# A change to a kernel

A Trainium2 kernel in raw Bass for eight cores. Each change is traced through the code before it is run; then its result is given, and at the end why.

## The inputs

From the reference program:

~~~python
kernel_name = 'mk_seq_postln_d1_jaxref_2048_572356'
def setup_inputs(seed: int = 0):
    np.random.seed(seed)
    _w = jnp.asarray
    def _L0_attn_setup():
        import jax, jax.numpy as jnp
        import numpy as np
        D_MODEL = 2048
        NHEAD = 16
        LN_EPS = 1e-05
        key = jax.random.key(seed)
        ks = jax.random.split(key, 6)
        scale = 1.0 / np.sqrt(D_MODEL)
        return {'x': jax.random.normal(ks[0], (4, 4096, D_MODEL), dtype=jnp.float32), 'Wq': jax.random.normal(ks[1], (D_MODEL, D_MODEL), dtype=jnp.float32) * scale, 'Wv': jax.random.normal(ks[2], (D_MODEL, D_MODEL), dtype=jnp.float32) * scale, 'Wg': jax.random.normal(ks[3], (D_MODEL, D_MODEL), dtype=jnp.float32) * scale, 'Wo': jax.random.normal(ks[4], (D_MODEL, D_MODEL), dtype=jnp.float32) * scale, 'beta': jnp.full((NHEAD,), -0.2, dtype=jnp.float32), 'ln_g': jnp.ones((D_MODEL,), dtype=jnp.float32), 'ln_b': jnp.zeros((D_MODEL,), dtype=jnp.float32)}
    _L0_attn_in = _L0_attn_setup()
    def _L0_ffn_setup():
        import jax, jax.numpy as jnp
        import numpy as np
        HIDDEN = 2048
        INTER = 8192
        BATCH, LOCAL_SEQ = (2, 4096)
        key = jax.random.key(seed)
        k1, k2, k3 = jax.random.split(key, 3)
        h_shard = jax.random.normal(k1, (BATCH, LOCAL_SEQ, HIDDEN), dtype=jnp.float32)
        w_gate_up = jax.random.normal(k2, (2 * INTER, HIDDEN), dtype=jnp.float32) * 0.02
        w_down = jax.random.normal(k3, (HIDDEN, INTER), dtype=jnp.float32) * 0.02
        return {'h_shard': h_shard, 'w_gate_up': w_gate_up, 'w_down': w_down}
    _L0_ffn_in = _L0_ffn_setup()
    _d = {
        "L0_attn_x": _L0_attn_in["x"],
        "L0_attn_Wq": _L0_attn_in["Wq"],
        "L0_attn_Wv": _L0_attn_in["Wv"],
        "L0_attn_Wg": _L0_attn_in["Wg"],
        "L0_attn_Wo": _L0_attn_in["Wo"],
        "L0_attn_beta": _L0_attn_in["beta"],
        "L0_attn_ln_g": _L0_attn_in["ln_g"],
        "L0_attn_ln_b": _L0_attn_in["ln_b"],
        "L0_ffn_w_gate_up": _L0_ffn_in["w_gate_up"],
        "L0_ffn_w_down": _L0_ffn_in["w_down"],
    }
    _x0 = _d["L0_attn_x"]
    _d["L0_attn_x"] = jax.random.normal(jax.random.fold_in(jax.random.key(seed), 1), (4, 2048, 2048), dtype=_x0.dtype)
    del _x0
    return _d
~~~

## The kernel

This version passes the check below. Parts that the changes do not touch are left out, as marked.

~~~python
import contextlib
import numpy as np
import concourse.bass as bass
import concourse.mybir as mybir
from concourse.bass_utils import run_bass_kernel_spmd
F32 = mybir.dt.float32
BF16 = mybir.dt.bfloat16
AF = mybir.ActivationFunctionType
ALU = mybir.AluOpType
AX = mybir.AxisListType
AP = bass.AP
D = 2048
TOK = 1024
INTER = 8192
H = 16
KT = D // 128
NCH = TOK // 128
NT = 512
NPAIR = INTER // 128
WP = 8
NW = NPAIR // WP
EPS = 1e-5
NWARM = 14
NPAN = 3 * KT - 12
RING = 8
GURING = 3
NPL = 2
WRING = 5
KB = 1024
BLOCKS = [(0, 2), (2, 7), (7, 16)]
SIDE0 = [[], [(2, 3), (3, 5), (5, 7)], [(7, 9), (9, 11), (11, 13), (13, 15), (15, 16)]]
PANELS = [4, 2, 1]
def sum_count(b, side, g):
    return g // 2 + 1 + 4 * side if b == 0 else 12 + 24 * (b - 1) + 8 * side + g + 1
def bank_of(g):
    return g % 6
def panel_slot(i):
    return i % RING
def panel_count(i):
    return i // RING + 1
def unit_of(u):
    return u % NPL, u // NPL
def prods(j):
    return 7 * (j - NPL + 1)
def wd_count(m):
    return 32 * (m // 8) + 8 * (m % 8 // 2) + 8
def wd_home(m):
    return (m % WRING, m // WRING + 1) if m < 8 * NW - 3 else (WRING + m - (8 * NW - 3), 1)
def last_bank(i):
    return (5 + i) % 8
def last_pieces(ci):
    whole = [(n * 512, 512, n) for n in range(4)]
    return whole if ci < NCH - 1 else whole[:3] + [(1536, 256, 3), (1792, 256, 3)]
ROW_CUTS = (0, 640, 1216, D)
def build_program():
    nc = bass.Bass("TRN2", target_bir_lowering=False)
    dram = lambda n, sh: nc.dram_tensor(n, sh, F32, kind="ExternalInput").ap()
# ... lines 58 to 64 left out
    wo = dram("wo", [128, KT * D])
    wgu = dram("wgu", [NPAIR * 128, 2 * KT * 128])
    wd = dram("wd", [NW * 4 * 128, WP * 512])
    beta16 = dram("beta16", [1, H])
    lng_col = dram("lng_col", [128, KT])
    lnb_col = dram("lnb_col", [128, KT])
    ln1_row = nc.dram_tensor("ln1_row", [2, TOK], F32).ap()
    out_loc = nc.dram_tensor("out_loc", [TOK, D], F32, kind="ExternalOutput").ap()
    es = contextlib.ExitStack()
    sem = lambda n: es.enter_context(nc.semaphore(n))
    small = lambda n, sh, dt: es.enter_context(nc.sbuf_tensor(n, sh, dt))
    arena = small("arena", [128, 192 * KB // 4], F32)
    base = nc.sbuf_base - 192 * KB
    RA, RB, RC, RD = base, base + 32 * KB, base + 64 * KB, base + 128 * KB
    at = lambda n, sh, dt, off: nc.alloc_sbuf_tensor_at(n, sh, dt, offset=off)
    act = at("act", [128, NCH * D], BF16, RA)
    x_f = at("x_f", [128, 2 * TOK], F32, RA)
    w_f = at("w_f", [128, 2 * 512], F32, RA + 8 * KB)
    xT = at("xT", [128, KT * TOK], BF16, RB)
    gu = at("gu", [128, GURING * 2 * D], BF16, RB)
    t1 = at("t1", [128, 2 * D], BF16, RB + 24 * KB)
    wo_s = at("wo_s", [128, KT * D], BF16, RC)
    xcar = at("xcar", [128, NCH * D], BF16, RC + 32 * KB)
    nsum = at("nsum", [128, 2 * 3072], BF16, RC)
    hbuf = at("hbuf", [128, WP * TOK], BF16, RC + 12 * KB)
    wd_s = at("wd_s", [128, WRING * 4 * 512], BF16, RC + 28 * KB)
    t6 = at("t6", [128, 2 * D], BF16, RC + 48 * KB)
    t7 = at("t7", [128, 2 * D], BF16, RC + 56 * KB)
    ring = at("ring", [128, RING * KT * 128], BF16, RD)
    part = [at("part01", [128, 16 * NT], F32, RD + 32 * KB), at("part2", [128, 8 * NT], F32, RC)]
    ring2 = at("ring2", [128, KT * 512], BF16, RC + 16 * KB)
    gate = at("gate", [128, 8 * TOK], BF16, RD + 32 * KB)
    st = at("st", [128, TOK], F32, RD + 48 * KB)
    sq = at("sq", [128, TOK], F32, RD + 52 * KB)
    s1 = at("s1", [128, TOK], F32, RD + 56 * KB)
    s2 = at("s2", [128, TOK], F32, RD + 60 * KB)
    acc = at("acc", [128, NCH * D], F32, RD)
    atmp = small("atmp", [128, 2 * TOK], F32)
    abase = nc.sbuf_base - 8 * KB
    xb = at("xb", [128, 2 * D], BF16, abase)
    xsq = at("xsq", [128, 256], F32, abase)
    sil = small("sil", [128, 2 * NT], F32)
    tmp = at("tmp", [128, 6 * NT], F32, abase)
    warm = at("warm", [128, NT], BF16, nc.sbuf_base - 4 * KB)
    wr = at("wr", [128, 128], F32, nc.sbuf_base - 4 * KB)
    sbase = nc.sbuf_base - 4 * KB
    red = at("red", [128, 64], F32, sbase)
    gat = at("gat", [32, 4 * 64], F32, sbase + 256)
    tot = at("tot", [32, 64], F32, sbase + 1280)
    lnm = at("lnm", [32, 64], F32, sbase + 1536)
    lnv = at("lnv", [32, 64], F32, sbase + 1792)
    lns = at("lns", [32, 64], F32, sbase + 2048)
    lnt = at("lnt", [32, 64], F32, sbase + 2304)
    junk = at("junk", [128, 2 * NT], F32, nc.sbuf_base - 4 * KB)
    lng = small("lng", [128, KT], F32)
    lnb = small("lnb", [128, KT], F32)
    lam = small("lam", [128, H], F32)
    ll = small("ll", [128, H], F32)
    cfl = small("cfl", [128, 1], F32)
    rcol = small("rcol", [128, NCH], F32)
    wred = small("wred", [128, NCH * H], BF16)
    x0s = small("x0s", [128, KT], BF16)
    ecol = small("ecol", [128, H * KT], BF16)
    epsc = small("epsc", [128, 1], F32)
    bns = small("bns", [128, 2 * 24], F32)
    mv = small("mv", [128, 2 * 2], F32)
    rn = small("rn", [128, 2 * 2], F32)
    fs = small("fs", [128, 2 * 16], F32)
    fm = small("fm", [128, 2 * 2], F32)
    fv = small("fv", [128, 2], F32)
    fe = small("fe", [128, 2], F32)
    fr = small("fr", [128, 2 * 2], F32)
    P = [es.enter_context(nc.psum_tensor(f"p{i}", [128, 512], F32)) for i in range(8)]
    def act_k(k, n2=None):
        if n2 is None:
            return AP(act, k * 128, [[NCH * D, 128], [D, NCH], [1, 128]])
        return AP(act, n2 * 4 * D + k * 128, [[NCH * D, 128], [D, 4], [1, 128]])
    def as_chunks(t, width, off, n):
        return AP(t, off, [[width, 128], [128, n], [1, 128]])
    d_small = sem("d_small")
    d_h = [sem(f"d_h{k}") for k in range(2)]
    d_st = [[sem(f"d_st{b}_{i}") for i in range(len(p))] for b, p in enumerate(SIDE0)]
    d_ws = [[[sem(f"d_w{b}_{e}_{i}") for i in range(4 // PANELS[b])] for e in (1, 2)] for b in range(3)]
    d_ring = [sem(f"d_ring{i}") for i in range(RING)]
    d_car, d_wo = sem("d_car"), sem("d_wo")
    d_gat, d_lnw, d_lnb = sem("d_gat"), sem("d_lnw"), sem("d_lnb")
    d_xr = [sem(f"d_xr{i}") for i in range(NCH)]
    d_tr = [sem(f"d_tr{i}") for i in range(NCH)]
    d_gu = [sem(f"d_gu{i}") for i in range(GURING)]
    d_wd = [sem(f"d_wd{i}") for i in range(WRING + 3)]
    d_out = sem("d_out")
    s_st, s_grp, s_z, s_wo = sem("s_st"), sem("s_grp"), sem("s_z"), sem("s_wo")
    s_gate, s_up, s_dn, s_prod = sem("s_gate"), sem("s_up"), sem("s_dn"), sem("s_prod")
    s_k, s_ts, s_ws = sem("s_k"), sem("s_ts"), sem("s_ws")
    s_d45, s_c21, s_d12, s_c12 = sem("s_d45"), sem("s_c21"), sem("s_d12"), sem("s_c12")
    s_c11, s_c22 = sem("s_c11"), sem("s_c22")
    s_iota, s_fsc = sem("s_iota"), sem("s_fsc")
    s_castw, s_pact, s_table = sem("s_castw"), sem("s_pact"), sem("s_table")
    s_lam, s_ll, s_wexp, s_qev, s_col = sem("s_lam"), sem("s_ll"), sem("s_wexp"), sem("s_qev"), sem("s_col")
    s_sq, s_std, s_aff, s_gsil = sem("s_sq"), sem("s_std"), sem("s_aff"), sem("s_gsil")
    s_std2, s_xb, s_fsil = sem("s_std2"), sem("s_xb"), sem("s_fsil")
    s_fsq, s_fstd, s_on2 = sem("s_fsq"), sem("s_fstd"), sem("s_on2")
    s_warm, s_castx, s_pdve = sem("s_warm"), sem("s_cast"), sem("s_pdve")
    s_x0, s_wmul, s_wred, s_e, s_scan = sem("s_x0"), sem("s_wmul"), sem("s_wred"), sem("s_e"), sem("s_scan")
    s_y, s_s1, s_s2, s_msq, s_var = sem("s_y"), sem("s_s1"), sem("s_s2"), sem("s_msq"), sem("s_var")
    s_trn, s_red, s_tot, s_mean = sem("s_trn"), sem("s_red"), sem("s_tot"), sem("s_mean")
    s_rstd, s_ln1, s_ar, s_a, s_y2 = sem("s_rstd"), sem("s_ln1"), sem("s_ar"), sem("s_a"), sem("s_y2")
    s_lnt = sem("s_lnt")
    s_wev, s_bn, s_mv, s_rs2, s_nm2 = sem("s_wev"), sem("s_bn"), sem("s_mv"), sem("s_rs2"), sem("s_nm2")
    s_accn, s_fh, s_dacc = sem("s_accn"), sem("s_fh"), sem("s_dacc")
    s_fsum, s_fmean, s_fvar, s_fsq5 = sem("s_fsum"), sem("s_fmean"), sem("s_fvar"), sem("s_fsq5")
    s_frs, s_fnm, s_on1 = sem("s_frs"), sem("s_fnm"), sem("s_on1")
    def part_of(side, g):
        t = part[side // 2]
        return t, (8 if side == 2 else 16) * NT, (8 * (side % 2) + g) * NT
    def temp(q, i):
        o = (3 * (q % 2) + i) * NT
        return tmp[:, o:o + NT]
    def half_tok(t, off, row, n):
        return AP(t, off, [[NCH * D if t is act else 2 * D, 128], [row, 4], [1, n]])
    def raw(j, block):
        o = (j % GURING) * 2 * D + block * 1024
        return gu[:, o:o + 1024]
    def wsum(j, i):
        o = (j % 2) * 3072 + i * 1024
        return nsum[:, o:o + 1024]
    def h_at(j, n2):
        o = (j % WP) * TOK + n2 * NT
        return hbuf[:, o:o + NT]
    blk = es.enter_context(nc.Block())
    @blk.sync
    def _(sy):
        for k in range(2):
            sy.dma_start(x_f[:, k * TOK:(k + 1) * TOK], x_t[:, k * TOK:(k + 1) * TOK]).then_inc(d_h[k], 16)
        sy.wait_ge(s_st, 64)
        sy.dma_start(lam[:, :], AP(beta16.tensor, 0, [[0, 128], [1, H]])).then_inc(d_small, 16)
        sy.dma_start(cfl[:, :], AP(cflag.tensor, 0, [[0, 128], [1, 1]])).then_inc(d_small, 16)
        sy.dma_start(lng[:, :], lng_col).then_inc(d_small, 16)
        sy.dma_start(lnb[:, :], lnb_col).then_inc(d_small, 16)
        sy.wait_ge(s_red, 2)
        for e in range(2):
            sy.dma_start(gat[:, e * 64:(e + 1) * 64], red[32 * e:32 * e + 32, :]).then_inc(d_gat, 16)
        sy.wait_ge(s_lnt, 1)
        sy.dma_start(AP(ln1_row.tensor, 0, [[32, 32], [TOK, 2], [1, 32]]),
                     AP(lnt, 0, [[64, 32], [32, 2], [1, 32]])).then_inc(d_lnw, 16)
        sy.wait_ge(d_lnw, 16)
        for t1, e in ((s2, 1), (s1, 0)):
            sy.dma_start(t1[:, :], AP(ln1_row.tensor, e * TOK, [[0, 128], [1, TOK]])).then_inc(d_lnb, 16)
        for ci in (2, 3, 0, 1, 4, 5, 6, 7):
            if ci < 4:
                sy.wait_ge(s_grp, {2: 60, 3: 64, 0: 68, 1: 72}[ci])
            elif ci == 4:
                sy.wait_ge(s_y2, 12)
            elif ci == 5:
                sy.wait_ge(s_y2, 16)
            sy.dma_start(acc[:, ci * D:(ci + 1) * D],
                         x_loc[ci * 128:(ci + 1) * 128, :]).then_inc(d_xr[ci], 16)
        for c in range(NCH):
            sy.wait_ge(s_wo, 4 * (c + 1))
            sy.wait_ge(s_xb, c + 1)
            sy.dma_start_transpose(AP(act, c * D, [[NCH * D, 128], [128, KT], [1, 128]]),
                                   xb[:, (c % 2) * D:(c % 2 + 1) * D]).then_inc(d_tr[c], 16)
        for ci in range(NCH):
            for e in range(2):
                sy.wait_ge(s_on1, 2 * ci + e + 1)
                sy.dma_start(out_loc[ci * 128:(ci + 1) * 128, ROW_CUTS[e]:ROW_CUTS[e + 1]],
                             acc[:, ci * D + ROW_CUTS[e]:ci * D + ROW_CUTS[e + 1]]).then_inc(d_out, 16)
        sy.wait_ge(d_out, 16 * 3 * NCH)
    @blk.gpsimd
    def _(g):
        def startup(b, i):
            k0, k1 = SIDE0[b][i]
            g.dma_start(xT[:, k0 * TOK:k1 * TOK], x_t[:, k0 * TOK:k1 * TOK]).then_inc(d_st[b][i], 16)
            g.dma_start(ring[:, k0 * 512:k1 * 512], wq0[:, k0 * 512:k1 * 512]).then_inc(d_st[b][i], 16)
        def other_side(b, side, i):
            k0, k1 = BLOCKS[b]
            n = PANELS[b] * (k1 - k0) * 128
            o = k0 * 512 + i * n
            dst = ring[:, KT * 512 + o:KT * 512 + o + n] if side == 1 else ring2[:, o:o + n]
            src = wq12[:, (side - 1) * KT * 512 + o:(side - 1) * KT * 512 + o + n]
            g.dma_start(dst, src).then_inc(d_ws[b][side - 1][i], 16)
        def panel(i):
            s = panel_slot(i)
            if i >= 8:
                g.wait_ge(s_grp, 2 * (i - 8) + 2)
            else:
                g.wait_ge(s_st, 56 if i < 4 else 64)
            g.dma_start(ring[:, s * D:(s + 1) * D],
                        wpan[i * 128:(i + 1) * 128, :]).then_inc(d_ring[s], 16)
        def carry(c):
            g.dma_start(xcar[:, c * D:(c + 1) * D],
                        x_car[c * 128:(c + 1) * 128, :]).then_inc(d_car, 16)
        for b in range(3):
            for i in range(len(SIDE0[b])):
                startup(b, i)
            for side in (1, 2):
                for i in range(4 // PANELS[b]):
                    other_side(b, side, i)
            if b == 0:
                g.iota(rcol[:, :], [[-128, NCH]], base=TOK - 1, channel_multiplier=-1,
                       allow_small_or_imprecise_dtypes=True)
                g.memset(epsc[:, :], EPS).then_inc(s_iota, 1)
        g.memset(fs[:, :], 0.0).then_inc(s_fsc, 1)
        g.wait_ge(s_fsc, 1)
        for m in range(2):
            g.memset(fs[:, m * 16 + 15:m * 16 + 16], EPS * D * D).then_inc(s_fsc, 1)
        for i in range(4):
            panel(i)
        for c in range(NCH):
            carry(c)
        panel(4)
        for i in range(5, NPAN):
            panel(i)
            if i % 2 == 1:
                k = (i - 5) // 2
                if k == 0:
                    g.wait_ge(s_pdve, sum_count(2, 2, 7))
                if k == 8:
                    g.wait_ge(s_z, 2)
                g.dma_start(wo_s[:, k * D:(k + 1) * D], wo[:, k * D:(k + 1) * D]).then_inc(d_wo, 16)
        g.wait_ge(s_grp, 72)
        def pair(j):
            if GURING <= j < GURING + NPL:
                g.wait_ge(s_up, NPL + j - GURING + 1)
            elif j >= GURING + NPL:
                g.wait_ge(s_prod, prods(j - GURING))
            g.dma_start(gu[:, (j % GURING) * 2 * D:(j % GURING + 1) * 2 * D],
                        wgu[j * 128:(j + 1) * 128, :]).then_inc(d_gu[j % GURING], 16)
        def down_piece(m):
            slot = wd_home(m)[0]
            if slot < WRING:
                if m >= WRING:
                    g.wait_ge(s_dn, wd_count(m - WRING))
                dst = wd_s[:, slot * 2048:(slot + 1) * 2048]
            else:
                i = slot - WRING
                g.wait_ge(s_prod, prods(NPAIR - 3 + i // 2))
                o = ((NPAIR - 3 + i // 2) % GURING) * 2 * D + (i % 2) * 2048
                dst = gu[:, o:o + 2048]
            r = m // 2
            g.dma_start(dst, wd[r * 128:(r + 1) * 128, (m % 2) * 2048:(m % 2 + 1) * 2048]
                        ).then_inc(d_wd[slot], 16)
        for j in range(GURING):
            pair(j)
        g.wait_ge(s_wo, 32)
        for m in range(WRING):
            down_piece(m)
        for w in range(NW):
            for jj in range(WP):
                j = w * WP + jj + GURING
                if j < NPAIR:
                    pair(j)
            for m in range(8 * w + WRING, 8 * w + WRING + 8):
                if m < 8 * NW - 3:
                    down_piece(m)
        for m in range(8 * NW - 3, 8 * NW):
            down_piece(m)
    @blk.tensor
    def _(t):
        t.wait_ge(s_warm, 1)
        for _ in range(NWARM):
            t.matmul(P[7][:, :], warm[:, 0:128], warm[:, :], start=True, stop=True)
        def startup_mm(b, side, g, k):
            p, n2 = g // 2, g % 2
            k0, k1 = BLOCKS[b]
            if side == 0:
                w = ring[:, k * 512 + p * 128:k * 512 + (p + 1) * 128]
            else:
                o = k0 * 512 + (p * (k1 - k0) + k - k0) * 128
                w = ring[:, KT * 512 + o:KT * 512 + o + 128] if side == 1 else ring2[:, o:o + 128]
            return t.matmul(P[g][:, :], w, xT[:, k * TOK + n2 * NT:k * TOK + (n2 + 1) * NT],
                            start=(k == k0), stop=(k == k1 - 1))
        def startup_bank(b, side, g):
            if side == 0 and b == 0:
                return
            b0, side0 = (b, side - 1) if side else (b - 1, 2)
            if b0 == 0 and g % 2:
                t.wait_ge(s_pact, g // 2 + 1 + 4 * side0)
            else:
                t.wait_ge(s_pdve, sum_count(b0, side0, g))
        for b in range(3):
            for k in range(*BLOCKS[b]):
                if b == 0:
                    t.wait_ge(s_castw, k + 1)
                    t.wait_ge(s_castx, 2 * k + 1)
                for i, (k0, k1) in enumerate(SIDE0[b]):
                    if k == k0:
                        t.wait_ge(d_st[b][i], 32)
                for g in ([0, 2, 4, 6, 1, 3, 5, 7] if k == 0 else range(8)):
                    if b == 0 and g == 1:
                        t.wait_ge(s_castx, 2 * k + 2)
                    if k == BLOCKS[b][0]:
                        startup_bank(b, 0, g)
                    mm = startup_mm(b, 0, g, k)
                    if k == BLOCKS[b][1] - 1:
                        mm.then_inc(s_st, 1)
            for side in (1, 2):
                for g in range(8):
                    if g % (2 * PANELS[b]) == 0:
                        t.wait_ge(d_ws[b][side - 1][g // (2 * PANELS[b])], 16)
                    startup_bank(b, side, g)
                    for k in range(*BLOCKS[b]):
                        mm = startup_mm(b, side, g, k)
                    mm.then_inc(s_st, 1)
        def panel_mm(i, g, n2, k):
            s = panel_slot(i)
            return t.matmul(P[bank_of(g)][:, :],
                            ring[:, s * D + k * 128:s * D + (k + 1) * 128],
                            xT[:, k * TOK + n2 * NT:k * TOK + (n2 + 1) * NT],
                            start=(k == 0), stop=(k == KT - 1))
        def panel_group(i, g, n2):
            for k in range(KT):
                mm = panel_mm(i, g, n2, k)
            mm.then_inc(s_grp, 1)
        def bank_free(g):
            old = g - 6
            if old < 0:
                t.wait_ge(s_pdve, sum_count(2, 2, g))
            elif old < 8:
                t.wait_ge(s_qev, old + 1)
            elif old < 40:
                t.wait_ge(s_scan, 2 * ((old - 8) // 2) + (2 if old % 2 == 0 else 1))
            else:
                t.wait_ge(s_gsil, old - 40 + 1)
        for i in range(4):
            t.wait_ge(d_ring[panel_slot(i)], 16 * panel_count(i))
            for n2 in range(2):
                g = 2 * i + n2
                bank_free(g)
                if i < 3:
                    panel_group(i, g, n2)
                    continue
                t.wait_ge(d_car, 16 * NCH)
# ... lines 398 to 410 left out
        for h in range(H):
            i = 4 + h
            t.wait_ge(d_ring[panel_slot(i)], 16 * panel_count(i))
            for e in range(2):
                g = 8 + 2 * h + e
                bank_free(g)
                if e == 1:
                    t.wait_ge(s_col, h + 1)
                panel_group(i, g, 1 - e)
        for dt in range(KT):
            i = 20 + dt
            t.wait_ge(d_ring[panel_slot(i)], 16 * panel_count(i))
            for e in range(2):
                g = 40 + 2 * dt + e
                bank_free(g)
                if dt == 0 and e == 1:
                    t.wait_ge(s_col, H + 1)
                panel_group(i, g, 1 - e)
        def wo_mm(ci, n, k):
            return t.matmul(P[(4 * ci + n) % 8][:, :],
                            act[:, ci * D + k * 128:ci * D + (k + 1) * 128],
                            wo_s[:, k * D + n * 512:k * D + (n + 1) * 512],
                            start=(k == 0), stop=(k == KT - 1))
        t.wait_ge(d_wo, 16 * KT)
        for n in range(4):
            t.wait_ge(s_gsil, [27, 28, 29, 30][n])
            for k in range(KT - 1):
                t.wait_ge(s_y2, k + 1)
                wo_mm(0, n, k)
        t.wait_ge(s_y2, KT)
        for n in range(4):
            wo_mm(0, n, KT - 1).then_inc(s_wo, 1)
        for ci in range(1, NCH):
            for n in range(4):
                idx = 4 * ci + n
                if idx >= 8:
                    t.wait_ge(s_wev, idx - 7)
                elif idx == 6:
                    t.wait_ge(s_e, H)
                elif idx == 7:
                    t.wait_ge(s_pdve, sum_count(2, 2, 7))
                for k in range(KT):
                    mm = wo_mm(ci, n, k)
                mm.then_inc(s_wo, 1)
        def unit(u):
            j, n2 = unit_of(u)
            gb, ub = P[u % 2], P[2 + u % 2]
            t.wait_ge(d_gu[j % GURING], 16)
            if u % NPL == 0:
                for c in range(4 * n2, 4 * n2 + 4):
                    t.wait_ge(d_tr[c], 16)
            if u < 2:
                t.wait_ge(s_wev, 25 + u)
            else:
                t.wait_ge(s_fsil, u - 1)
            for k in range(KT):
                mm = t.matmul(gb[:, :], raw(j, 3 if k < 8 else 1)[:, k % 8 * 128:(k % 8 + 1) * 128],
                              half_tok(act, n2 * 4 * D + k * 128, D, 128),
                              start=(k == 0), stop=(k == KT - 1))
            mm.then_inc(s_gate, 1)
            if u < 2:
                t.wait_ge(s_wev, 27 + u)
            else:
                t.wait_ge(s_fh, u - 1)
            for k in range(KT):
                mm = t.matmul(ub[:, :], raw(j, 2 if k < 8 else 0)[:, k % 8 * 128:(k % 8 + 1) * 128],
                              half_tok(act, n2 * 4 * D + k * 128, D, 128),
                              start=(k == 0), stop=(k == KT - 1))
            mm.then_inc(s_up, 1)
        def product(bank, left, right, off, row, fresh=True):
            for k in range(8):
                mm = t.matmul(P[bank][:, :], left[:, k * 128:(k + 1) * 128],
                              half_tok(right, off + k * 128, row, 128),
                              start=(fresh and k == 0), stop=(k == 7),
                              skip_group_check=not fresh)
            mm.then_inc(s_prod, 1)
        def quad(j):
            q = j - NPL
            old = 2 * NPL + 2 * (q - 1)
            t.wait_ge(d_gu[j % GURING], 16 * (j // GURING + 1))
            t.wait_ge(s_ws, 3 * (q + 1))
            if q:
                t.wait_ge(s_k, 2 * (q - 1) + 1)
            else:
                t.wait_ge(s_fsil, 3)
            product(0, wsum(j, 0), act, 0, D)
            if q:
                t.wait_ge(s_k, 2 * (q - 1) + 2)
            else:
                t.wait_ge(s_fsil, 4)
            product(1, wsum(j, 1), act, 4 * D + 1024, D)
            t.wait_ge(s_fh, old + 1)
            if not q:
                t.wait_ge(s_ts, 4)
            product(2, raw(j, 0), act, 1024, D)
            if q:
                t.wait_ge(s_fsil, old + 2)
            else:
                t.wait_ge(s_fh, 4)
            product(3, wsum(j, 2), t1, 0, 1024)
            if q:
                t.wait_ge(s_fh, old + 2)
            else:
                t.wait_ge(s_wev, 29)
                t.wait_ge(s_ts, 5)
            product(4, raw(j, 3), act, 4 * D, D)
            t.wait_ge(s_d12, q + 1)
            product(3, raw(j, 1), t7, 0, 1024, fresh=False)
            t.wait_ge(s_c12, q + 1)
            product(4, raw(j, 2), t6, 0, 1024, fresh=False)
        def down_rhs(w, n, kk, c0, cw):
            slot = wd_home(8 * w + 2 * n + kk // 4)[0]
            o = kk % 4 * 512 + c0
            if slot < WRING:
                return wd_s[:, slot * 2048 + o:slot * 2048 + o + cw]
            i = slot - WRING
            o += ((NPAIR - 3 + i // 2) % GURING) * 2 * D + (i % 2) * 2048
            return gu[:, o:o + cw]
        def down_group(w, bank, ci, n, c0, cw):
            for kk in range(WP):
                if ci == 0 and kk % 4 == 0:
                    slot, count = wd_home(8 * w + 2 * n + kk // 4)
                    t.wait_ge(d_wd[slot], 16 * count)
                mm = t.matmul(P[bank][:, 0:cw], hbuf[:, kk * TOK + ci * 128:kk * TOK + (ci + 1) * 128],
                              down_rhs(w, n, kk, c0, cw), start=(kk == 0), stop=(kk == WP - 1))
            mm.then_inc(s_dn, 1)
        for u in range(2 * NPL):
            unit(u)
        for w in range(NW):
            for j in range(max(w * WP, NPL), (w + 1) * WP):
                quad(j)
            t.wait_ge(s_fh, 2 * WP * (w + 1) - 1)
            if w < NW - 1:
                for n in range(4):
                    for ci in range(NCH):
                        q = 32 * w + 8 * n + ci
                        if n == 0 and ci == 4:
                            t.wait_ge(s_fh, 2 * WP * (w + 1))
                        if q < 3:
                            t.wait_ge(s_wev, 32)
                        else:
                            t.wait_ge(s_dacc, q - 2)
                        down_group(w, 5 + q % 3, ci, n, 0, 512)
                continue
            for ci in range(NCH):
                for pi, (c0, cw, n) in enumerate(last_pieces(ci)):
                    i = 4 * ci + pi
                    if i < 3:
                        t.wait_ge(s_dacc, 32 * w)
                    elif i < 8:
                        t.wait_ge(s_fh, 2 * WP * NW)
                        t.wait_ge(s_fsil, 2 * WP * NW)
                    else:
                        t.wait_ge(s_dacc, 32 * w + i - 7)
                    down_group(w, last_bank(i), ci, n, c0 % 512, cw)
    @blk.scalar
    def _(sc):
        for k in range(2):
            sc.dma_start(w_f[:, k * 512:(k + 1) * 512], wq0[:, k * 512:(k + 1) * 512]).then_inc(d_h[k], 16)
        sc.wait_ge(s_warm, 1)
        sc.activation(junk[:, 512:513], warm[:, 0:1], AF.Copy).then_inc(s_table, 1)
# ... lines 572 to 591 left out
        def column(h):
            if h == 0:
                sc.wait_ge(s_grp, 7)
            else:
                sc.wait_ge(s_grp, 8 + 2 * h)
            if h < H:
                sc.wait_ge(s_e, h + 1)
            col = AP(xT, 0, [[KT * TOK, 128], [TOK, KT]])
            src = ecol[:, h * KT:(h + 1) * KT] if h < H else x0s[:, :]
            sc.activation(col, src, AF.Copy).then_inc(s_col, 1)
        def square(h):
            sc.wait_ge(s_y, h + 1)
            if h >= 2:
                sc.wait_ge(s_s2, h - 1)
            dst = s2 if h == 0 else sq
            sc.activation(as_chunks(dst, TOK, 0, NCH), act_k(h), AF.Square).then_inc(s_sq, 1)
# ... lines 608 to 614 left out
        def silu(dt):
            for e in range(2):
                gi, n2 = 2 * dt + e, 1 - e
                if dt >= 8:
                    sc.wait_ge(s_y2, dt - 7)
                sc.wait_ge(s_grp, 40 + gi + 1)
                off = (dt % 8) * TOK + n2 * NT
                sc.activation(gate[:, off:off + NT], P[bank_of(40 + gi)][:, :],
                              AF.Silu).then_inc(s_gsil, 1)
        def affine(k):
            sc.wait_ge(s_a, k + 1)
            if k >= 2:
                sc.wait_ge(s_y2, k - 1)
            dst = st if k % 2 == 0 else sq
            sc.activation(dst[:, :], atmp[:, (k % 2) * TOK:(k % 2 + 1) * TOK], AF.Identity,
                          scale=lng[:, k:k + 1], bias=lnb[:, k:k + 1]).then_inc(s_aff, 1)
# ... lines 631 to 643 left out
        def ln2(c):
            m = (c % 2) * 2
            sc.wait_ge(s_mv, c + 1)
            sc.activation(rn[:, m:m + 1], mv[:, m + 1:m + 2], AF.Sqrt,
                          bias=epsc[:, 0:1]).then_inc(s_std2, 1)
            sc.wait_ge(s_nm2, c + 1)
            if c >= 2:
                sc.wait_ge(d_tr[c - 2], 16)
            sc.activation(xb[:, (c % 2) * D:(c % 2 + 1) * D], acc[:, c * D:(c + 1) * D], AF.Identity,
                          scale=rn[:, m:m + 1], bias=rn[:, m + 1:m + 2]).then_inc(s_xb, 1)
        def ffn_silu(u):
            sc.wait_ge(s_gate, u + 1)
            if u >= 2:
                sc.wait_ge(s_fh, u - 1)
            sc.activation(sil[:, (u % 2) * NT:(u % 2 + 1) * NT], P[u % 2][:, :],
                          AF.Silu).then_inc(s_fsil, 1)
        def quad_act(q):
            sc.wait_ge(s_prod, 7 * q + 1)
            if q >= 2:
                sc.wait_ge(s_c22, q - 1)
            elif q == 0:
                sc.wait_ge(d_tr[6], 16)
                sc.wait_ge(d_tr[7], 16)
            sc.activation(temp(q, 0), P[0][:, :], AF.Copy).then_inc(s_k, 1)
            sc.wait_ge(s_prod, 7 * q + 2)
            if q:
                sc.wait_ge(s_fh, 2 * NPL + 2 * (q - 1) if q >= 2 else 2 * NPL)
            sc.activation(temp(q, 1), P[1][:, :], AF.Copy).then_inc(s_k, 1)
            sc.wait_ge(s_c12, q + 1)
            sc.activation(temp(q, 1), temp(q, 1), AF.Silu).then_inc(s_fsil, 1)
            sc.wait_ge(s_c11, q + 1)
            sc.activation(temp(q, 2), P[3][:, :], AF.Silu).then_inc(s_fsil, 1)
        for c in range(NCH):
            ln2(c)
        for u in range(2 * NPL):
            ffn_silu(u)
        for q in range(NPAIR - NPL):
            quad_act(q)
        sc.wait_ge(s_fsc, 3)
# ... lines 683 to 704 left out
    def _(v):
# ... lines 706 to 746 left out
        for h in range(H):
            v.scalar_tensor_tensor(ecol[:, h * KT:(h + 1) * KT],
                                   AP(P[6], h, [[512, 128], [H, KT]]), lam[:, h:h + 1],
                                   x0s[:, :], ALU.mult, ALU.add).then_inc(s_e, 1)
        v.wait_ge(s_qev, 8)
        v.wait_ge(s_pdve, sum_count(2, 2, 7))
        for h in range(H):
# ... lines 754 to 757 left out
            v.tensor_tensor_scan(st[:, 0:NT], decay, P[bank_of(8 + 2 * h + 1)][:, :], 0.0,
                                 ALU.mult, ALU.add).then_inc(s_scan, 1)
            v.wait_ge(s_scan, 2 * h + 1)
            v.tensor_tensor_scan(st[:, NT:TOK], decay, P[bank_of(8 + 2 * h)][:, :],
                                 st[:, NT - 1:NT], ALU.mult, ALU.add).then_inc(s_scan, 1)
            v.wait_ge(s_scan, 2 * h + 2)
            v.tensor_mul(act_k(h), act_k(h), as_chunks(st, TOK, 0, NCH)).then_inc(s_y, 1)
# ... lines 765 to 779 left out
        v.wait_ge(s_s2, H - 2)
        v.tensor_add(s2[:, :], s2[:, :], sq[:, :]).then_inc(s_s2, 1)
        v.wait_ge(s_s2, H - 1)
        v.transpose(atmp[:, TOK:2 * TOK], s2[:, :]).then_inc(s_trn, 1)
        for e in range(2):
            v.wait_ge(s_trn, e + 1)
            v.tensor_reduce(red[:, e * 32:(e + 1) * 32], AP(atmp, e * TOK, [[2 * TOK, 128], [32, 32], [1, 32]]),
                            AX.X, ALU.add).then_inc(s_red, 1)
        v.wait_ge(d_gat, 64)
        v.tensor_reduce(tot[:, :], AP(gat, 0, [[256, 32], [1, 64], [64, 4]]), AX.X, ALU.add).then_inc(s_tot, 1)
        v.wait_ge(s_tot, 1)
        v.tensor_scalar_mul(lnm[:, :], tot[:, :], 1.0 / D).then_inc(s_mean, 1)
        v.wait_ge(s_mean, 1)
        v.tensor_mul(tot[:, 0:32], lnm[:, 0:32], lnm[:, 0:32]).then_inc(s_msq, 1)
        v.wait_ge(s_msq, 1)
        v.tensor_sub(lnv[:, 0:32], lnm[:, 32:64], tot[:, 0:32]).then_inc(s_var, 1)
        v.wait_ge(s_std, 1)
        v.reciprocal(lns[:, 32:64], lnv[:, 32:64]).then_inc(s_rstd, 1)
        v.wait_ge(s_rstd, 1)
        v.scalar_tensor_tensor(lns[:, 0:32], lnm[:, 0:32], -1.0, lns[:, 32:64],
                               ALU.mult, ALU.mult).then_inc(s_ln1, 1)
        v.wait_ge(s_ln1, 1)
        v.transpose(lnt[:, :], lns[:, :]).then_inc(s_lnt, 1)
        v.wait_ge(d_lnb, 32)
        def normalise(k):
            if k >= 2:
                v.wait_ge(s_aff, k - 1)
            a = as_chunks(atmp, 2 * TOK, (k % 2) * TOK, NCH)
            v.tensor_mul(a, act_k(k), as_chunks(s2, TOK, 0, NCH)).then_inc(s_ar, 1)
            v.wait_ge(s_ar, k + 1)
            v.tensor_add(a, a, as_chunks(s1, TOK, 0, NCH)).then_inc(s_a, 1)
        normalise(0)
        for k in range(KT):
            if k + 1 < KT:
                normalise(k + 1)
            v.wait_ge(s_aff, k + 1)
            v.wait_ge(s_gsil, 2 * k + 2)
            src = st if k % 2 == 0 else sq
            v.tensor_mul(act_k(k), as_chunks(src, TOK, 0, NCH),
                         as_chunks(gate, 8 * TOK, (k % 8) * TOK, NCH)).then_inc(s_y2, 1)
        for ci in range(NCH):
            m = ci % 2
            v.wait_ge(d_xr[ci], 16)
            for n in range(4):
                idx = 4 * ci + n
                sl = acc[:, ci * D + n * 512:ci * D + (n + 1) * 512]
                v.wait_ge(s_wo, idx + 1)
                v.tensor_add(sl, P[idx % 8][:, :], sl).then_inc(s_wev, 1)
                v.wait_ge(s_wev, idx + 1)
                v.bn_stats(bns[:, m * 24 + n * 6:m * 24 + n * 6 + 6], sl).then_inc(s_bn, 1)
            v.wait_ge(s_bn, 4 * ci + 4)
            if ci >= 2:
                v.wait_ge(s_std2, ci - 1)
            v.bn_aggr(mv[:, 2 * m:2 * m + 2], bns[:, m * 24:m * 24 + 24]).then_inc(s_mv, 1)
            v.wait_ge(s_std2, ci + 1)
            v.reciprocal(rn[:, 2 * m:2 * m + 1], rn[:, 2 * m:2 * m + 1]).then_inc(s_rs2, 1)
            v.wait_ge(s_rs2, ci + 1)
            v.scalar_tensor_tensor(rn[:, 2 * m + 1:2 * m + 2], mv[:, 2 * m:2 * m + 1], -1.0,
                                   rn[:, 2 * m:2 * m + 1], ALU.mult, ALU.mult).then_inc(s_nm2, 1)
            v.wait_ge(s_xb, ci + 1)
            v.wait_ge(s_nm2, ci + 1)
            v.tensor_scalar(acc[:, ci * D:(ci + 1) * D], acc[:, ci * D:(ci + 1) * D],
                            rn[:, 2 * m:2 * m + 1], rn[:, 2 * m + 1:2 * m + 2],
                            ALU.mult, ALU.add).then_inc(s_accn, 1)
        def down_sum(q, ci, n):
            sl = acc[:, ci * D + n * 512:ci * D + (n + 1) * 512]
            v.wait_ge(s_dn, q + 1)
            if q < 32:
                v.wait_ge(s_accn, NCH)
            else:
                v.wait_ge(s_dacc, q - 31)
            v.tensor_add(sl, sl, P[5 + q % 3][:, :]).then_inc(s_dacc, 1)
        def weight_sums(j):
            q = j - NPL
            v.wait_ge(d_gu[j % GURING], 16 * (j // GURING + 1))
            if q >= 2:
                v.wait_ge(s_prod, prods(j - 2))
            r = (j % GURING) * 2 * D
            o = (j % 2) * 3072
            v.tensor_add(nsum[:, o:o + 2048], gu[:, r:r + 2048], gu[:, r + 2048:r + 4096]).then_inc(s_ws, 1)
            v.tensor_add(wsum(j, 2), raw(j, 0), raw(j, 3)).then_inc(s_ws, 1)
            v.wait_ge(s_ws, 3 * q + 1)
            v.tensor_sub(gu[:, r + 1024:r + 3072], gu[:, r + 1024:r + 3072],
                         AP(gu, r, [[GURING * 2 * D, 128], [3072, 2], [1, 1024]])).then_inc(s_ws, 1)
        B11, B12 = half_tok(act, 0, D, 1024), half_tok(act, 4 * D, D, 1024)
        B21, B22 = half_tok(act, 1024, D, 1024), half_tok(act, 4 * D + 1024, D, 1024)
        def plain_mul(u):
            j, n2 = unit_of(u)
            v.wait_ge(s_up, u + 1)
            v.wait_ge(s_fsil, u + 1)
            v.tensor_mul(h_at(j, n2), sil[:, (u % 2) * NT:(u % 2 + 1) * NT],
                         P[2 + u % 2][:, :]).then_inc(s_fh, 1)
        def quad_sums(j):
            q = j - NPL
            if q and j + 1 < NPAIR:
                weight_sums(j + 1)
            v.wait_ge(s_k, 2 * q + 2)
            v.wait_ge(s_prod, 7 * q + 3)
            v.tensor_sub(temp(q, 2), P[2][:, :], temp(q, 1)).then_inc(s_d45, 1)
            v.tensor_add(P[2][:, :], P[2][:, :], temp(q, 0)).then_inc(s_c21, 1)
            v.wait_ge(s_prod, 7 * q + 4)
            v.wait_ge(s_c21, q + 1)
            v.tensor_sub(temp(q, 0), P[3][:, :], temp(q, 0)).then_inc(s_d12, 1)
            v.wait_ge(s_prod, 7 * q + 5)
            v.wait_ge(s_d45, q + 1)
            v.tensor_add(temp(q, 1), P[4][:, :], temp(q, 1)).then_inc(s_c12, 1)
            if q == 0:
                weight_sums(j + 1)
            v.wait_ge(s_prod, 7 * q + 6)
            v.tensor_add(P[3][:, :], P[3][:, :], temp(q, 2)).then_inc(s_c11, 1)
            if j % WP == 0:
                v.wait_ge(s_dn, 32 * (j // WP))
            v.wait_ge(s_c21, q + 1)
            v.wait_ge(s_fsil, 2 * NPL + 2 * q + 2)
            v.tensor_mul(h_at(j, 0), temp(q, 2), P[2][:, :]).then_inc(s_fh, 1)
            v.wait_ge(s_prod, 7 * q + 7)
            v.wait_ge(s_d12, q + 1)
            v.tensor_add(P[4][:, :], P[4][:, :], temp(q, 0)).then_inc(s_c22, 1)
            v.wait_ge(s_c22, q + 1)
            v.tensor_mul(h_at(j, 1), temp(q, 1), P[4][:, :]).then_inc(s_fh, 1)
        v.wait_ge(s_wo, 32)
        plain_mul(0)
        for c in range(NCH):
            v.wait_ge(d_tr[c], 16)
        v.tensor_add(t1[:, :], B11, B22).then_inc(s_ts, 1)
        weight_sums(NPL)
        plain_mul(1)
        v.tensor_add(t6[:, :], B11, B12).then_inc(s_ts, 1)
        v.tensor_add(t7[:, :], B21, B22).then_inc(s_ts, 1)
        plain_mul(2)
        plain_mul(3)
        v.tensor_sub(B21, B21, B11).then_inc(s_ts, 1)
        v.tensor_sub(B12, B12, B22).then_inc(s_ts, 1)
        for w in range(NW):
            for j in range(max(w * WP, NPL), (w + 1) * WP):
                quad_sums(j)
            if w < NW - 1:
                for i in range(32):
                    down_sum(32 * w + i, i % 8, i // 8)
        v.wait_ge(s_fsc, 3)
        for ci in range(NCH):
            m = ci % 2
            pieces = last_pieces(ci)
            for pi, (c0, cw, n) in enumerate(pieces):
                q = 32 * (NW - 1) + 4 * ci + pi
                if ci >= 2:
                    v.wait_ge(s_fsum, ci - 1)
                sl = acc[:, ci * D + c0:ci * D + c0 + cw]
                v.wait_ge(s_dn, q + 1)
                v.wait_ge(s_dacc, 32 * (NW - 2) + 8 * n + ci + 1)
                v.scalar_tensor_tensor(sl, P[last_bank(4 * ci + pi)][:, 0:cw], 1.0, sl, ALU.mult, ALU.add,
                                       accum_out=fs[:, m * 16 + pi:m * 16 + pi + 1]).then_inc(s_dacc, 1)
            v.wait_ge(s_dacc, 32 * (NW - 1) + 4 * ci + len(pieces))
            if len(pieces) > 4:
                v.scalar_tensor_tensor(xsq[:, 0:cw], sl, float(D), sl, ALU.mult, ALU.mult,
                                       accum_out=fs[:, m * 16 + 12:m * 16 + 13]).then_inc(s_fsq5, 1)
                v.wait_ge(s_fsq5, 1)
            v.wait_ge(s_fsq, 4 * ci + 4)
            v.tensor_reduce(fm[:, 2 * m:2 * m + 2], AP(fs, m * 16, [[32, 128], [8, 2], [1, 8]]),
                            AX.X, ALU.add).then_inc(s_fsum, 1)
            v.wait_ge(s_fsum, ci + 1)
            v.scalar_tensor_tensor(fv[:, m:m + 1], fm[:, 2 * m:2 * m + 1], fm[:, 2 * m:2 * m + 1],
# ... lines 942 to 955 left out
_NC_CACHE = {}
def _get_nc():
    if "nc" not in _NC_CACHE:
        _NC_CACHE["nc"] = build_program()
    return _NC_CACHE["nc"]
def _panels(w, width):
    K, N = w.shape
    return w.reshape(K // 128, 128, N // width, width).transpose(2, 1, 0, 3).reshape(
        (N // width) * 128, (K // 128) * width)
# ... lines 965 to 994 left out
def kernel(L0_attn_x, L0_attn_Wq, L0_attn_Wv, L0_attn_Wg, L0_attn_Wo,
           L0_attn_beta, L0_attn_ln_g, L0_attn_ln_b,
           L0_ffn_w_gate_up, L0_ffn_w_down):
    B, S, _ = L0_attn_x.shape
# ... lines 999 to 1012 left out
~~~

## The check

Each version is built for the chip and then run in the instruction-level simulator with its race detector on. The run must end, and the outputs must be finite and agree with the reference within bounds. A version can fail by a data race, a semaphore race, a deadlock, NaN or inf, wrong values, a read of memory that it has not written, or a refusal by the build. The simulator fills memory that was never written with NaN and refuses most reads of bytes that still belong to an earlier tile.

## Change 1, to the kernel above

~~~diff
--- before.py
+++ after.py
@@ -155,7 +155,7 @@
     d_out = sem("d_out")
     s_st, s_grp, s_z, s_wo = sem("s_st"), sem("s_grp"), sem("s_z"), sem("s_wo")
     s_gate, s_up, s_dn, s_prod = sem("s_gate"), sem("s_up"), sem("s_dn"), sem("s_prod")
-    s_k, s_ts, s_ws = sem("s_k"), sem("s_ts"), sem("s_ws")
+    s_k, s_ts, s_ws, s_gs = sem("s_k"), sem("s_ts"), sem("s_ws"), sem("s_gs")
     s_d45, s_c21, s_d12, s_c12 = sem("s_d45"), sem("s_c21"), sem("s_d12"), sem("s_c12")
     s_c11, s_c22 = sem("s_c11"), sem("s_c22")
     s_iota, s_fsc = sem("s_iota"), sem("s_fsc")
@@ -304,6 +304,12 @@
             r = m // 2
             g.dma_start(dst, wd[r * 128:(r + 1) * 128, (m % 2) * 2048:(m % 2 + 1) * 2048]
                         ).then_inc(d_wd[slot], 16)
+        def diagonal_sum(j):
+            q = j - NPL
+            g.wait_ge(d_gu[j % GURING], 16 * (j // GURING + 1))
+            if q >= 2:
+                g.wait_ge(s_prod, prods(j - 2))
+            g.tensor_tensor(wsum(j, 2), raw(j, 0), raw(j, 3), ALU.add).then_inc(s_gs, 1)
         for j in range(GURING):
             pair(j)
         g.wait_ge(s_wo, 32)
@@ -314,6 +320,8 @@
                 j = w * WP + jj + GURING
                 if j < NPAIR:
                     pair(j)
+                if j <= NPAIR:
+                    diagonal_sum(j - 1)
             for m in range(8 * w + WRING, 8 * w + WRING + 8):
                 if m < 8 * NW - 3:
                     down_piece(m)
@@ -488,7 +496,8 @@
             q = j - NPL
             old = 2 * NPL + 2 * (q - 1)
             t.wait_ge(d_gu[j % GURING], 16 * (j // GURING + 1))
-            t.wait_ge(s_ws, 3 * (q + 1))
+            t.wait_ge(s_ws, 2 * (q + 1))
+            t.wait_ge(s_gs, q + 1)
             if q:
                 t.wait_ge(s_k, 2 * (q - 1) + 1)
             else:
@@ -857,8 +866,8 @@
             r = (j % GURING) * 2 * D
             o = (j % 2) * 3072
             v.tensor_add(nsum[:, o:o + 2048], gu[:, r:r + 2048], gu[:, r + 2048:r + 4096]).then_inc(s_ws, 1)
-            v.tensor_add(wsum(j, 2), raw(j, 0), raw(j, 3)).then_inc(s_ws, 1)
-            v.wait_ge(s_ws, 3 * q + 1)
+            v.wait_ge(s_ws, 2 * q + 1)
+            v.wait_ge(s_gs, q + 1)
             v.tensor_sub(gu[:, r + 1024:r + 3072], gu[:, r + 1024:r + 3072],
                          AP(gu, r, [[GURING * 2 * D, 128], [3072, 2], [1, 1024]])).then_inc(s_ws, 1)
         B11, B12 = half_tok(act, 0, D, 1024), half_tok(act, 4 * D, D, 1024)
~~~

### Trace

1. The diff by hunk.
   - Semaphores: a new `s_gs`.
   - gpsimd: a new `diagonal_sum(j)`, which waits on `d_gu` and, for q >= 2, on `s_prod`. It adds `raw(j, 0)` and `raw(j, 3)` of `gu` into `wsum(j, 2)` of `nsum` and increments `s_gs`.
   - gpsimd loop: `if j <= NPAIR: diagonal_sum(j - 1)` after `pair(j)`.
   - tensor `quad`: the wait `s_ws >= 3*(q+1)` becomes `s_ws >= 2*(q+1)` plus `s_gs >= q+1`.
   - vector `weight_sums`: the middle add goes. The wait before the subtract becomes `s_ws >= 2*q+1` plus `s_gs >= q+1`.

2. Semaphore supply. The data semaphores come to 1+2+8+14+8+2+3+8+8+3+8+1 = 66, and the listed `s_` names are under 100. One more stays below the 256 on the core, of which some are reserved. No memory is allocated.

3. Operand legality. `g.tensor_tensor(wsum(j, 2), raw(j, 0), raw(j, 3), ALU.add)` takes three [128, 1024] bf16 views, all in SBUF. The skill's GPSIMD page lists TENSOR_TENSOR add as a Pool operation, slower than VectorE, and bars PSUM. No PSUM is named, and the three views agree in shape and dtype. The argument order is output, two inputs, operator. The legality question closes.

4. Which j run? In the loop j = w*8+jj+3 runs 3 to 66. `j <= 64` gives `diagonal_sum` of 2 to 63, so q = 0 to 61: 62 increments, one for each of the 62 quads. j = 3 gives pair 2, j = 34 gives pair 33, and j = 64 gives pair 63 with no `pair` call. At j = 65 and 66 nothing runs.

5. Does the sum read loaded weights? For j=2 it waits `d_gu[2] >= 16`, from the preloaded `pair(2)`. For j=3 it waits `d_gu[0] >= 32`: pair 0 and `pair(3)`, the latter issued one trip earlier. For j=63 it waits `d_gu[0] >= 352`, and slot 0 has then received pairs 0,3,...,63, which is 22 loads. The next load of a slot comes later in the same program, and only after that pair's products. So 16*(j//3+1) is the full count of all loads issued so far, and it cannot be met by a later load.

6. Does vector overwrite blocks 0 or 3 while Pool reads them? The subtract writes `gu[:, r + 1024:r + 3072]`, blocks 1 and 2. Its second operand steps 3072 and reads blocks 0 and 3. The surviving `nsum` add only reads `gu`. All overlaps with Pool are reads, and the extra `s_gs` wait protects more than is needed.

7. Destination bytes. `wsum(j, 2)` is elements (j%2)*3072+2048 to +3072; vector's add writes (j%2)*3072 to +2048. The two are disjoint. The first tenant of slot 0 is j=2 and of slot 1 is j=3, with no earlier `nsum` user, but the region overlaps `wo_s` at RC. Pool passed `g.wait_ge(s_wo, 32)`, the completion of all 4*8 output-projection groups, so the reads of `wo_s` are over. `part2`, older still, was left before the `wo_s` load, which waits for `sum_count(2, 2, 7)`.

8. Reuse of `wsum(j, 2)`. For j=4, q=2, the wait is `s_prod >= prods(2)` = 7, all seven products of quad 2, the previous user of slot 0. For j=33 it is prods(31) = 210 = 7*30, ending with quad 31 (q=29). For j=63 it is prods(61) = 420 = 7*60, ending with quad 61 (q=59). Each wait covers the last reader.

9. The reader's side. `quad(j)` waits `s_gs >= q+1` before any product, so product 3 reads a finished sum. `pair(j+3)` waits `prods(j)`, which follows that wait, so Pool's reads of the ring slot are also done before it is refilled. The last `down_piece` loads into `gu`, m = 61 to 63, wait prods(61) and prods(62) and likewise follow.

10. Counts. `weight_sums` now increments `s_ws` twice. For q=0 the add gives 1, the subtract waits 1 and gives 2; quad 2 waits 2. For q=30 these are 61, 61, 62, 62. For q=61 they are 123, 123, 124, 124. Only vector increments `s_ws`, only Pool `s_gs`. The skill warns that Pool cores may run ahead into the next instruction, yet an instruction completes only when all eight cores finish. Each core takes instructions in order, so the `s_gs` values mean what they say. No sum reads another sum's output either.

11. Is there a cycle at the start? Vector calls `weight_sums(2)` before `plain_mul(1)`, and it now needs `s_gs >= 1`. `diagonal_sum(2)` sits behind `pair(3)`, which waits `s_up >= 3`, the end of unit 2. Unit 2 needs `s_fsil >= 1` for its gate and `s_fh >= 1` for its up bank. `plain_mul(0)` supplies `s_fh` 1 and stands before `weight_sums(2)`. Units 0 and 1 need only `s_wev` up to 28, `d_tr` and loads. So `s_up` reaches 3 without `plain_mul(1)`. Next, `pair(4)` waits `s_up >= 4`; unit 3 needs `s_fh >= 2` from `plain_mul(1)`, which follows `weight_sums(2)`, already released. The margin is one unit, but the chain closes.

12. Steady state. `quad_sums(2)` calls `weight_sums(3)`, needing `diagonal_sum(3)` behind `pair(4)`: unit 3 is over by then. In general `quad_sums(j)` calls `weight_sums(j+1)` first, needing `diagonal_sum(j+1)` behind `pair(j+2)`, which waits prods(j-1). Quad j-1's products need only vector work in `quad_sums(j-1)`, already issued. For j=3 this is `s_prod >= 7`, quad 2.

13. Window edges. After w=0 Pool has issued sums to 9, then down pieces 5 to 12, waiting `s_dn` from 8 up to 32. The tensor queue reaches those groups after quads 2 to 7, whose sums are out; vector then drains 32 `down_sum`s. `weight_sums(8)` and `weight_sums(9)` need sums 8 and 9, out already. `weight_sums(10)` comes in `quad_sums(9)`, after `s_dn` 32. The w=6 edge shifts by 48: sums to 57 are out before the blocking pieces. At w=7, m starts at 61, so that window's loop issues no pieces, and sum 63 stands ahead of the last three.

14. Left-out lines include parts of `quad_act`, other vector and scalar code and the host layout; no printed user of `s_ws` beyond `quad` and `weight_sums` exists. The riskiest new access is the wait of `weight_sums(2)` on a sum queued behind `pair(3)`; `plain_mul(0)` before it, with unit 2's `t.wait_ge(s_fh, u - 1)` of only 1, closes it. No race or miscount was found, and the arithmetic is the same sum into bf16. The forecast is a pass.

Verdict before the run: it passes the check (chance of passing: 91 in 100).

### Result

The version passed the check.

## Why change 1 passed

A near version deadlocked:

~~~text
DeadlockException: Deadlock detected!
simulate(): machine quiescent with 5 timeline(s) still parked — deadlock:
  Core 0: PE waits for PL, PL waits for PE.
  Core 0: PE is stuck at I-3948 (EventSemaphore, just before kernel.py:543): d_wd0 (Sem157) is 16 and must be >= 32. PL I-356 (DMACopy, kernel.py:305) would add 16, but comes 3 instructions after I-353, where PL is stuck; 11 more instructions would add to it.
  Core 0: PL is stuck at I-353 (EventSemaphore, just before kernel.py:312): s_prod (Sem173) is 42 and must be >= 49. PE I-4101 (Matmult, kernel.py:490) would add 1, but comes 153 instructions after I-3948, where PE is stuck; 391 more instructions would add to it.
[cut]
~~~

From that version to this one:

~~~diff
--- before.py
+++ after.py
@@ -316,5 +316,4 @@
         for m in range(WRING):
             down_piece(m)
-        diagonal_sum(NPL)
         for w in range(NW):
             for jj in range(WP):
@@ -322,5 +321,6 @@
                 if j < NPAIR:
                     pair(j)
-                    diagonal_sum(j)
+                if j <= NPAIR:
+                    diagonal_sum(j - 1)
             for m in range(8 * w + WRING, 8 * w + WRING + 8):
                 if m < 8 * NW - 3:
~~~

It holds because Pool never puts a sum whose product count lies beyond the window edge ahead of that window's down pieces. In window 0, j runs from 3 to 10. With `if j <= NPAIR:` / `diagonal_sum(j - 1)` the last sum before `down_piece(5)` is `diagonal_sum(9)`. Its wait is `prods(7)` = 7*6 = 42, exactly what quads 2 to 7 supply before the tensor queue enters its down groups. There is no slack.

The near version called `diagonal_sum(j)` at once after `pair(j)`, so its last sum in window 0 was `diagonal_sum(10)`, which waits for `prods(8)` = 49. Quad 8 follows the down groups of window 0. The message shows this cycle: `s_prod` is 42 and must be >= 49 on PL, while PE waits for `d_wd0` >= 32. That count comes from `down_piece(5)`, the second load of slot 0, which is the DMA three instructions after PL's stuck wait.

The rule comes from the code and the message: both queues are in order, so a wait must not need work queued behind another queue's wait that itself needs work queued behind the first. The data is also safe: the sum waits for `prods(j - 2)` before it rewrites its `nsum` slot, and `quad(j)` waits for `s_gs`.

On a chip. No chip run of this version is shown, and a pass in the simulator leaves that open.

The trace in hindsight. The forecast was right. Step 13 decided it: sums up to 9 come before pieces 5 to 12. It did not write down that `diagonal_sum(9)` itself needs `prods(7)` = 42, met exactly by quads 2 to 7. Step 14 named the wait of `weight_sums(2)` as riskiest, whereas the near version broke at the window edge.

Step 12 is false in "Quad j-1's products need only vector work in `quad_sums(j-1)`": they also need `s_ws` and `s_fh` from earlier vector work, `s_gs` from Pool, and `s_k` and `s_fsil` from scalar. None of these lies behind the wait in question, so the conclusion stands. Step 14 is false in "Left-out lines include parts of `quad_act`": that function is printed in full, and the scalar lines left out stand elsewhere; the forecast does not rest on it.

The pass settles the start-up and window-edge doubts for the simulator.

To carry over. When work with a wait moves onto a queue that also issues loads, compare the last such wait before each blocking load with the count the consumer reaches before it needs that load; here 42 holds and 49 deadlocks.
